# A change to a kernel

A Trainium2 kernel in Tile for eight cores. Each change is traced through the code before it is run; then its result is given, and at the end why.

## The inputs

From the reference program:

~~~python
kernel_name = 'mk_sandwich_d1_jaxref_r4_695eff'
~~~

The reference program's inputs, by name, type and shape, before any split over the cores:

~~~text
L0_attn_x: bfloat16 [16, 1024, 256]
L0_attn_Wq: bfloat16 [128, 128]
L0_attn_Wk: bfloat16 [128, 128]
L0_attn_Wv: bfloat16 [128, 128]
L0_attn_Wo: bfloat16 [256, 128]
L0_attn_bo: bfloat16 [256]
L0_ffn_cn_w1: bfloat16 [256, 256]
L0_ffn_cn_b1: bfloat16 [256]
L0_ffn_cn_w2: bfloat16 [256, 128]
L0_ffn_cn_b2: bfloat16 [128]
L0_ffn_cn_w3: bfloat16 [128, 64]
L0_ffn_cn_b3: bfloat16 [64]
L0_ffn_cn_w4: bfloat16 [64, 1]
L0_ffn_cn_b4: bfloat16 [1]
L0_ffn_gc_w1: bfloat16 [256, 128]
L0_ffn_gc_b1: bfloat16 [128]
L0_ffn_gc_w2: bfloat16 [128, 64]
L0_ffn_gc_b2: bfloat16 [64]
L0_ffn_gc_w3: bfloat16 [64, 1]
L0_ffn_gc_b3: bfloat16 [1]
L0_ffn_adaptive_range: bfloat16 [1]
~~~

## The kernel

This version passes the check below.

~~~python
import concourse.bass as bass
import concourse.tile as tile
from concourse import mybir
from concourse.libnrt import (TRN2_NUM_CORES_PER_NODE, PhysicalAddress, get_dma_mask_from_physical,
                             logical_to_physical_core_id)
BF = mybir.dt.bfloat16
F32 = mybir.dt.float32
I32 = mybir.dt.int32
ACTF = mybir.ActivationFunctionType
ALU = mybir.AluOpType
AX = mybir.AxisListType
EPS = 1e-5
NB = 2
NT = 8
SAFE_SCORE = 72.0
CHUNKS = {"A0": (0, 0, 4), "A1": (0, 4, 4), "B0": (1, 0, 4), "B1a": (1, 4, 2), "B1b": (1, 6, 2)}
ORDER = ("A1", "alpha1", "B0", "finalB0", "alpha0", "finalA0", "finalB1a",
         "finalA1", "A0", "post", "B1b", "finalB1b", "B1a")
GATES = {"coupleB0": 8.2, "coupleB1b": 12.4, "coupleA0": 4.7}
NEAR = 0.15
def input_shard_spec() -> dict[str, tuple]:
    return {"L0_attn_x": (("core_a", "core_b", "hbm"), None, None)}
class Slots:
    def __init__(self, n):
        self.ends = [[0.0] for _ in range(n)]
    def when(self):
        return self.ends[0][0]
    def take(self):
        self.ends.pop(0)
        self.ends.append([float("inf")])
        return self.ends[-1]
class Kernel:
    def __init__(self, tc, ins, out):
        self.tc, self.nc, self.ins, self.out = tc, tc.nc, ins, out
        self.slot = None
    def load_inputs(self):
        nc, ins, cst = self.nc, self.ins, self.cst
        src = ins["L0_attn_x"]
        self.x = [cst.tile([128, NT, 256], BF, name=f"x{b}") for b in range(NB)]
        view = [src[b].rearrange("(p j) f -> p j f", j=NT) for b in range(NB)]
        piece = lambda eng, b, h: eng.dma_start(out=self.x[b][:, 4 * h:4 * h + 4, :], in_=view[b][:, 4 * h:4 * h + 4, :])
        self.w_raw = {}
        for n in ("Wk", "Wq", "Wv"):
            self.w_raw[n] = cst.tile([128, 128], BF, name=f"raw_{n}")
        weight = lambda eng, n: eng.dma_start(out=self.w_raw[n][:], in_=ins["L0_attn_" + n][:, :])
        piece(nc.sync, 0, 0)
        weight(nc.scalar, "Wk")
        weight(nc.scalar, "Wq")
        weight(nc.sync, "Wv")
        piece(nc.sync, 0, 1)
        piece(nc.sync, 1, 0)
        piece(nc.sync, 1, 1)
    def load_weights(self):
        nc, ins, cst = self.nc, self.ins, self.cst
        t = cst.tile([128, 2, 128], BF, name="raw_Wo")
        nc.sync.dma_start(out=t[:], in_=ins["L0_attn_Wo"].rearrange("(m p) f -> p m f", p=128))
        self.w_raw["Wo"] = t
        self.bo_raw = cst.tile([1, 256], BF, name="bo_raw")
        nc.sync.dma_start(out=self.bo_raw[:], in_=ins["L0_attn_bo"][:].unsqueeze(0))
        ld = nc.sync
        f = lambda n: ins["L0_ffn_" + n]
        self.w1 = cst.tile([128, 2, 256], BF, name="w1")
        ld.dma_start(out=self.w1[:], in_=f("cn_w1").rearrange("(k p) m -> p k m", p=128))
        self.w2 = cst.tile([128, 2, 128], BF, name="w2")
        ld.dma_start(out=self.w2[:], in_=f("cn_w2").rearrange("(k p) m -> p k m", p=128))
        self.w3 = cst.tile([128, 64], BF, name="w3")
        ld.dma_start(out=self.w3[:], in_=f("cn_w3")[:, :])
        self.g1 = cst.tile([128, 2, 128], BF, name="g1")
        ld.dma_start(out=self.g1[:], in_=f("gc_w1").rearrange("(k p) m -> p k m", p=128))
        self.g2 = cst.tile([128, 64], BF, name="g2")
        ld.dma_start(out=self.g2[:], in_=f("gc_w2")[:, :])
        self.w4c = cst.tile([64, 2], BF, name="w4c")
        ld.dma_start(out=self.w4c[:, 0:1], in_=f("cn_w4")[:, :])
        ld.dma_start(out=self.w4c[:, 1:2], in_=f("gc_w3")[:, :])
        self.bias_bf = cst.tile([128, 8], BF, name="bias_bf")
        nc.gpsimd.memset(self.bias_bf[:], 0.0)
        with nc.allow_non_contiguous_dma("bias columns, a few hundred elements"):
            for k in range(2):
                ld.dma_start(out=self.bias_bf[:, k:k + 1], in_=f("cn_b1")[128 * k:128 * k + 128].unsqueeze(1))
            ld.dma_start(out=self.bias_bf[:, 2:3], in_=f("cn_b2")[:].unsqueeze(1))
            ld.dma_start(out=self.bias_bf[:64, 3:4], in_=f("cn_b3")[:].unsqueeze(1))
            ld.dma_start(out=self.bias_bf[:, 4:5], in_=f("gc_b1")[:].unsqueeze(1))
            ld.dma_start(out=self.bias_bf[:64, 5:6], in_=f("gc_b2")[:].unsqueeze(1))
        self.scal_bf = cst.tile([128, 4], BF, name="scal_bf")
        for i, n in enumerate(("cn_b4", "gc_b3", "adaptive_range")):
            ld.dma_start(out=self.scal_bf[:, i:i + 1], in_=f(n)[:].unsqueeze(0).to_broadcast([128, 1]))
    def constants(self):
        nc, cst = self.nc, self.cst
        for name, dt in (("ident", BF), ("identf", F32)):
            t = cst.tile([128, 128], dt, name=name)
            nc.gpsimd.memset(t[:], 0.0)
            nc.gpsimd.affine_select(out=t[:], in_=t[:], compare_op=ALU.not_equal, fill=1.0, base=0,
                                    pattern=[[-1, 128]], channel_multiplier=1)
            setattr(self, name, t)
        self.half = cst.tile([128, 16], F32, name="half")
        nc.gpsimd.memset(self.half[:], -0.5)
        self.eps = cst.tile([128, 1], F32, name="eps")
        nc.gpsimd.memset(self.eps[:], EPS)
        self.kmask = cst.tile([128, 4], F32, name="kmask")
        nc.vector.tensor_reduce(out=self.kmask[:], in_=self.identf[:].rearrange("p (j m d) -> p m j d", j=4, m=4),
                                axis=AX.XY, op=ALU.add)
    def value_pads(self, b, eng):
        eng.memset(self.vp[b][:], 0.0)
        eng.memset(self.vp[b][:, :, :, 8:9], 1.0)
    def constants2(self):
        nc, cst = self.nc, self.cst
        self.hsel = cst.tile([128, 16], BF, name="hsel")
        with nc.allow_low_precision("zeros and ones"):
            nc.vector.tensor_reduce(out=self.hsel[:], in_=self.identf[:].rearrange("p (h d) -> p h d", d=8),
                                    axis=AX.X, op=ALU.add)
        self.sel = cst.tile([128, 4, 144], BF, name="sel")
        nc.gpsimd.memset(self.sel[:], 0.0)
        rows = self.ident[:].rearrange("p (j r) -> p j r", j=4)
        for m in range(4):
            nc.gpsimd.tensor_copy(self.sel[:, m, 0:128].rearrange("p (j m d) -> p j m d", j=4, m=4)[:, :, m, :],
                                  rows[:, :, 0:8])
            nc.gpsimd.tensor_copy(self.sel[:, m, 128:144].rearrange("p (j m) -> p j m", j=4)[:, :, m:m + 1],
                                  rows[:, :, 8:9])
        self.ones = cst.tile([128, 128], BF, name="ones")
        nc.gpsimd.memset(self.ones[:], 1.0)
        self.row0 = cst.tile([128, 128], BF, name="row0")
        nc.gpsimd.memset(self.row0[:], 0.0)
        nc.gpsimd.memset(self.row0[0:1, :], 1.0)
        nc.gpsimd.memset(self.kept[:], 0.0)
        nc.gpsimd.memset(self.fresh[:], 1.0)
        self.bo = cst.tile([128, 256], BF, name="bo")
        nc.gpsimd.memset(self.bo[:], 0.0)
        s = cst.tile([1, 2], F32, name="bo_sum")
        nc.vector.tensor_reduce(out=s[:, 0:1], in_=self.bo_raw[:], axis=AX.X, op=ALU.add)
        nc.vector.tensor_scalar(out=s[:, 1:2], in0=s[:, 0:1], scalar1=-1.0 / 256, scalar2=None, op0=ALU.mult)
        nc.vector.tensor_scalar(out=self.bo[0:1, :], in0=self.bo_raw[:], scalar1=s[:, 1:2], scalar2=None, op0=ALU.add)
    def constants3(self):
        nc, cst = self.nc, self.cst
        self.cmat = cst.tile([128, 3, 256], BF, name="cmat")
        nc.gpsimd.memset(self.cmat[:, 0:2, :], -1.0 / 256)
        nc.gpsimd.memset(self.cmat[:, 2, :], 1.0 / 256)
        for k in range(2):
            nc.vector.tensor_scalar(out=self.cmat[:, k, 128 * k:128 * k + 128], in0=self.identf[:], scalar1=-1.0 / 256,
                                    scalar2=None, op0=ALU.add)
        nc.vector.tensor_scalar(out=self.cmat[:, 2, 128:256], in0=self.identf[:], scalar1=-1.0, scalar2=1.0 / 256,
                                op0=ALU.mult, op1=ALU.add)
        self.bias = cst.tile([128, 8], F32, name="bias")
        nc.vector.tensor_copy(self.bias[:], self.bias_bf[:])
        self.scal = cst.tile([128, 4], F32, name="scal")
        nc.vector.tensor_scalar(out=self.scal[:, 0:2], in0=self.scal_bf[:, 0:2], scalar1=0.5, scalar2=None, op0=ALU.mult)
        self.sign = cst.tile([128, 1], F32, name="sign")
        nc.gpsimd.memset(self.sign[0:64, :], 1.0)
        nc.gpsimd.memset(self.sign[64:128, :], -1.0)
        nc.vector.tensor_scalar(out=self.scal[:, 2:3], in0=self.scal_bf[:, 2:3], scalar1=0.7, scalar2=None, op0=ALU.mult)
        nc.vector.tensor_scalar(out=self.scal[:, 3:4], in0=self.scal_bf[:, 2:3], scalar1=0.3, scalar2=self.sign[:],
                                op0=ALU.mult, op1=ALU.mult)
        self.w4 = cst.tile([64, 2, 128], BF, name="w4")
        nc.vector.tensor_copy(self.w4[:], self.w4c[:].unsqueeze(2).to_broadcast([64, 2, 128]))
    def transposed_weights(self, names):
        nc, cst = self.nc, self.cst
        for n in names:
            ps = self.s_tile()
            psb = ps[:, 0:64].bitcast(BF)
            nc.tensor.transpose(psb, self.w_raw[n][:], self.ident[:])
            t = cst.tile([128, 128], BF, name=f"{n}T")
            nc.scalar.copy(t[:], psb)
            setattr(self, n + "T", t)
    def transposed_wo(self):
        nc, cst = self.nc, self.cst
        ps = self.misc_tile()
        psb = ps[:, 0:128].bitcast(BF)
        for m in range(2):
            nc.tensor.transpose(psb[:, 128 * m:128 * m + 128], self.w_raw["Wo"][:, m, :], self.ident[:])
        s = cst.tile([128, 2], F32, name="wo_sum")
        nc.vector.tensor_reduce(out=s[:, 0:1], in_=psb, axis=AX.X, op=ALU.add)
        nc.vector.tensor_scalar(out=s[:, 1:2], in0=s[:, 0:1], scalar1=-1.0 / 256, scalar2=None, op0=ALU.mult)
        self.WoT = cst.tile([128, 256], BF, name="WoT")
        nc.vector.tensor_scalar(out=self.WoT[:], in0=psb, scalar1=s[:, 1:2], scalar2=None, op0=ALU.add)
    def s_tile(self):
        return self.ps.tile([128, 1024], F32, name="S", tag="S", bufs=3)
    def misc_tile(self):
        return self.ps.tile([128, 512], F32, name="misc", tag="misc", bufs=1)
    def rstd(self, out, var):
        nc = self.nc
        n = var.shape[1]
        tmp = self.sm.tile([128, 8], F32, name="ve", tag="ve", bufs=4)
        nc.gpsimd.tensor_scalar(out=tmp[:, 0:n], in0=var, scalar1=1.0, scalar2=EPS, op0=ALU.mult, op1=ALU.add)
        nc.gpsimd.tensor_tensor(out=out, in0=tmp[:, 0:n], in1=self.half[:, 0:n], op=ALU.pow)
    def moments(self, b, half, tiles=range(4), mv=None):
        nc, sm = self.nc, self.sm
        if mv is None:
            mv = sm.tile([128, 4, 2], F32, name="mv", tag="mv", bufs=4)
        for i in tiles:
            st = sm.tile([128, 6], F32, name="st", tag="st", bufs=6)
            nc.vector.bn_stats(out=st[:], in_=self.x[b][:, 4 * half + i, :])
            nc.vector.bn_aggr(out=mv[:, i, :], in_=st[:])
        return mv
    def scales(self, mv, on_act=False):
        nc, sm = self.nc, self.sm
        rs = sm.tile([128, 4], F32, name="rs", tag="rs", bufs=4)
        if on_act:
            ln = sm.tile([128, 4], F32, name="lnv", tag="lnv", bufs=2)
            nc.scalar.activation(out=ln[:], in_=mv[:, :, 1], func=ACTF.Ln, bias=self.eps[:])
            nc.scalar.activation(out=rs[:], in_=ln[:], func=ACTF.Exp, scale=-0.5)
        else:
            self.rstd(rs[:], mv[:, :, 1])
        return rs
    def normed(self, b, half, mv, rs):
        xl = self.wk.tile([128, 4, 128], BF, name="xl", tag="xl", bufs=2)
        for i in range(4):
            self.nc.vector.tensor_scalar(out=xl[:, i, :], in0=self.x[b][:, 4 * half + i, 0:128], scalar1=mv[:, i, 0:1],
                                         scalar2=rs[:, i:i + 1], op0=ALU.subtract, op1=ALU.mult)
        return xl
    def to_features(self, b, half, xl, psum):
        nc = self.nc
        ps = psum()
        psb = ps[:, 0:256].bitcast(BF)
        for i in range(4):
            nc.tensor.transpose(psb[:, 128 * i:128 * i + 128], xl[:, i, :], self.ident[:])
        nc.vector.tensor_copy(self.lT[b][:, 512 * half:512 * half + 512], psb)
    def keys(self, b, half, psum):
        nc = self.nc
        c = slice(512 * half, 512 * half + 512)
        ps = psum()
        nc.tensor.matmul(ps[:, 0:512], lhsT=self.WkT[:], rhs=self.lT[b][:, c], start=True, stop=True)
        nc.vector.tensor_scalar(out=self.kT[b][:, 0, c], in0=ps[:, 0:512], scalar1=self.kmask[:, 0:1], scalar2=None, op0=ALU.mult)
        kt = self.att.tile([128, 512], BF, name="kt", tag="kt", bufs=4)
        nc.vector.tensor_copy(kt[:], ps[:, 0:512])
        return kt
    def key_mask(self, b, half, kt, ms):
        c = slice(512 * half, 512 * half + 512)
        for m in ms:
            self.nc.vector.tensor_scalar(out=self.kT[b][:, m, c], in0=kt[:], scalar1=self.kmask[:, m:m + 1], scalar2=None,
                                         op0=ALU.mult)
    def queries(self, b, half, psum, on_act=False):
        nc = self.nc
        c = slice(512 * half, 512 * half + 512)
        ps = psum()
        nc.tensor.matmul(ps[:, 0:512], lhsT=self.WqT[:], rhs=self.lT[b][:, c], start=True, stop=True)
        if on_act:
            nc.scalar.copy(self.qT[b][:, c], ps[:, 0:512])
        else:
            nc.vector.tensor_copy(self.qT[b][:, c], ps[:, 0:512])
    def value_rows(self, b, half, psum):
        nc = self.nc
        ps = psum()
        for i in range(4):
            t = 4 * half + i
            nc.tensor.matmul(ps[:, 128 * i:128 * i + 128], lhsT=self.lT[b][:, 128 * t:128 * t + 128], rhs=self.WvT[:],
                             start=True, stop=True)
        nc.vector.tensor_copy(self.vp[b][:, 4 * half:4 * half + 4, :, 0:8],
                              ps[:, 0:512].rearrange("p (t h d) -> p t h d", t=4, h=16))
    def norms(self, b, half, kt, psum):
        nc = self.nc
        c = slice(512 * half, 512 * half + 512)
        sqs = []
        for src in (self.qT[b][:, c], kt[:]):
            sq = self.wk.tile([128, 512], BF, name="sq", tag="sq", bufs=2)
            nc.gpsimd.tensor_tensor(out=sq[:], in0=src, in1=src, op=ALU.mult)
            sqs.append(sq)
            yield
        yield
        for dst, sq in enumerate(sqs):
            ps = psum()
            nc.tensor.matmul(ps[0:16, 0:512], lhsT=self.hsel[:], rhs=sq[:], start=True, stop=True)
            nc.vector.tensor_reduce(out=self.nrm[b][:, dst, half:half + 1], in_=ps[0:16, 0:512], axis=AX.X, op=ALU.max)
            yield
    def bound(self, b, psum):
        nc, sm = self.nc, self.sm
        mx = sm.tile([16, 3], F32, name="mx", tag="mx", bufs=2)
        nc.vector.tensor_reduce(out=mx[:, 0:2], in_=self.nrm[b][:], axis=AX.X, op=ALU.max)
        nc.vector.tensor_tensor(out=mx[:, 2:3], in0=mx[:, 0:1], in1=mx[:, 1:2], op=ALU.mult)
        yield
        ps = psum()
        nc.tensor.transpose(ps[0:1, 0:16], mx[:, 2:3], self.identf[0:16, 0:16])
        top = sm.tile([1, 1], F32, name="top", tag="top", bufs=2)
        nc.vector.tensor_reduce(out=top[:], in_=ps[0:1, 0:16], axis=AX.X, op=ALU.max)
        ok = sm.tile([1, 1], F32, name="ok", tag="ok", bufs=2)
        nc.vector.tensor_scalar(out=ok[:], in0=top[:], scalar1=(4.0 * SAFE_SCORE) ** 2, scalar2=None, op0=ALU.is_le)
        if b == 0:
            self.ok0 = ok
        else:
            nc.vector.tensor_tensor(out=self.flag[:], in0=ok[:], in1=self.ok0[:], op=ALU.mult)
    def scores(self, step):
        nc = self.nc
        b, q0, w, m, kt = step
        es = []
        for pair in range(2):
            s = self.s_tile()
            for i in range(2):
                j = 2 * pair + i
                r = slice(32 * j, 32 * j + 32)
                for u in range(512 // w):
                    k0 = 128 * (kt + u)
                    nc.tensor.matmul(s[:, 512 * i + w * u:512 * i + w * u + w], lhsT=self.kT[b][r, m, k0:k0 + 128],
                                     rhs=self.qT[b][r, q0:q0 + w], start=True, stop=True)
            e = self.wk.tile([128, 1024], BF, name="E", tag="E", bufs=10)
            nc.scalar.activation(out=e[:], in_=s[:], func=ACTF.Exp, scale=0.25)
            es.append(e)
        return es
    def values(self, step, es):
        nc = self.nc
        b, q0, w, m, kt = step
        if kt == 0:
            self.acc = self.ps.tile([128, 512], F32, name="acc", tag="acc", bufs=1)
        n = 512 // w
        for u in range(n):
            for j in range(4):
                c = 512 * (j % 2) + w * u
                nc.tensor.matmul(self.acc[32 * j:32 * j + 32, 0:w], lhsT=self.vp[b][:, kt + u, 4 * j + m, :],
                                 rhs=es[j // 2][:, c:c + w], start=kt + u == 0, stop=kt + u == NT - 1)
        if kt + n == NT:
            dst = self.A[b][:, m, q0:q0 + w]
            if self.guarded:
                nc.vector.scalar_tensor_tensor(out=dst, in0=self.acc[:, 0:w], scalar=self.fresh[:], in1=self.kept[:],
                                               op0=ALU.mult, op1=ALU.add)
            else:
                nc.vector.tensor_copy(dst, self.acc[:, 0:w])
            self.stored.add((b, q0, m))
    def post(self, b, tiles, psum):
        def until(gen, n):
            for _ in range(n):
                next(gen, None)
        last = None
        for t in tiles:
            gen = self.post_tile(b, t, psum)
            until(gen, 2)
            yield
            if last is not None:
                until(last, 1)
                yield
            until(gen, 1)
            yield
            until(gen, 3)
            yield
            last = gen
        yield
        until(last, 1)
        yield
    def post_tile(self, b, t, psum):
        nc, sm, wk, note = self.nc, self.sm, self.wk, self.note
        mvy = sm.tile([128, 2], F32, name="mvy", tag="mvy", bufs=4)
        ry = sm.tile([128, 1], F32, name="ry", tag="ry", bufs=4)
        mvx = sm.tile([128, 2], F32, name="mvx", tag="mvx", bufs=4)
        rx = sm.tile([128, 1], F32, name="rx", tag="rx", bufs=4)
        c = slice(128 * t, 128 * t + 128)
        yield "PE"
        ps = psum()
        for m in range(4):
            nc.tensor.matmul(ps[:, 0:144], lhsT=self.A[b][:, m, c], rhs=self.sel[:, m, :], start=m == 0, stop=m == 3)
        rc = sm.tile([128, 16], F32, name="rc", tag="rc", bufs=4)
        nc.vector.reciprocal(rc[:], ps[:, 128:144])
        at = wk.tile([128, 16, 8], BF, name="at", tag="at", bufs=4)
        nc.vector.tensor_tensor(out=at[:], in0=ps[:, 0:128].rearrange("p (h d) -> p h d", d=8),
                                in1=rc[:].unsqueeze(2).to_broadcast([128, 16, 8]), op=ALU.mult)
        note("PE", 576, "DVE", 0.49)
        yield "PE"
        ps = psum()
        psb = ps[:, 0:64].bitcast(BF)
        nc.tensor.transpose(psb, at[:].rearrange("p h d -> p (h d)"), self.ident[:])
        aT = wk.tile([128, 128], BF, name="aT", tag="aT", bufs=4)
        nc.vector.tensor_copy(aT[:], psb)
        note("PE", 128, "DVE", 0.13)
        yield "PE"
        ps = psum()
        nc.tensor.matmul(ps[:, 0:256], lhsT=aT[:], rhs=self.WoT[:], start=True, stop=False)
        nc.tensor.matmul(ps[:, 0:256], lhsT=self.row0[:], rhs=self.bo[:], start=False, stop=True)
        st = sm.tile([128, 6], F32, name="st", tag="st", bufs=6)
        nc.vector.bn_stats(out=st[:], in_=ps[:, 0:256])
        nc.vector.bn_aggr(out=mvy[:], in_=st[:])
        self.rstd(ry[:], mvy[:, 1:2])
        note("PE", 512, "DVE", 0.52, "Pool", 0.76, held=True)
        slot = self.slot
        yield "DVE"
        nc.vector.scalar_tensor_tensor(out=self.x2[b][:, t, :], in0=ps[:, 0:256], scalar=ry[:],
                                       in1=self.x[b][:, t, :], op0=ALU.mult, op1=ALU.add)
        st = sm.tile([128, 6], F32, name="st", tag="st", bufs=6)
        nc.vector.bn_stats(out=st[:], in_=self.x2[b][:, t, :])
        nc.vector.bn_aggr(out=mvx[:], in_=st[:])
        self.rstd(rx[:], mvx[:, 1:2])
        note("DVE", 1.05, "Pool", 0.76, release=slot)
        yield "DVE"
        nc.vector.tensor_scalar(out=self.ln2[b][:, t, :], in0=self.x2[b][:, t, :], scalar1=mvx[:, 0:1],
                                scalar2=rx[:], op0=ALU.subtract, op1=ALU.mult)
        note("DVE", 0.26)
        yield "PE"
        ps = psum()
        psb = ps[:, 0:128].bitcast(BF).rearrange("p (k t) -> p k t", k=2)
        for k in range(2):
            nc.tensor.transpose(psb[:, k, :], self.ln2[b][:, t, 128 * k:128 * k + 128], self.ident[:])
        nc.vector.tensor_copy(self.f0[b][:, :, 128 * t:128 * t + 128], psb)
        note("PE", 256, "DVE", 0.2)
    def note(self, *chain, release=None, held=False):
        self.chain = [chain[i:i + 2] for i in range(0, len(chain), 2)]
        self.release, self.held = release, held
    def f_tile(self):
        self.slot = self.slots["F"].take()
        return self.ps.tile([128, 512], F32, name="F", tag="F", bufs=4)
    def p_tile(self):
        self.slot = self.slots["P"].take()
        return self.ps.tile([128, 512], F32, name="P", tag="P", bufs=3)
    def global_net(self, b):
        nc, sm, note = self.nc, self.sm, self.note
        yield "PE"
        ps = self.p_tile()
        for k in range(2):
            for t in range(NT):
                nc.tensor.matmul(ps[:, k:k + 1], lhsT=self.ln2[b][:, t, 128 * k:128 * k + 128],
                                 rhs=self.ones[:, 0:1], start=t == 0, stop=t == NT - 1)
        g = sm.tile([128, 2], BF, name="g", tag="g", bufs=2)
        nc.vector.tensor_scalar(out=g[:], in0=ps[:, 0:2], scalar1=1.0 / 1024, scalar2=None, op0=ALU.mult)
        note("PE", 700, "DVE", 0.07)
        yield "PE"
        ps = self.p_tile()
        for k in range(2):
            nc.tensor.matmul(ps[:, 0:1], lhsT=self.g1[:, k, :], rhs=g[:, k:k + 1], start=k == 0, stop=k == 1)
        a = sm.tile([128, 1], BF, name="ga", tag="ga", bufs=2)
        nc.scalar.activation(out=a[:], in_=ps[:, 0:1], func=ACTF.Gelu, bias=self.bias[:, 4:5])
        note("PE", 80, "ACT", 0.15)
        yield "PE"
        ps = self.p_tile()
        nc.tensor.matmul(ps[0:64, 0:1], lhsT=self.g2[:], rhs=a[:], start=True, stop=True)
        a2 = sm.tile([64, 1], BF, name="ga2", tag="ga2", bufs=2)
        nc.scalar.activation(out=a2[:], in_=ps[0:64, 0:1], func=ACTF.Gelu, bias=self.bias[0:64, 5:6])
        note("PE", 80, "ACT", 0.15)
        yield "PE"
        ps = self.p_tile()
        nc.tensor.matmul(ps[:, 0:1], lhsT=self.w4[:, 1, :], rhs=a2[:], start=True, stop=True)
        tg = sm.tile([128, 1], F32, name="tg", tag="tg", bufs=2)
        nc.scalar.activation(out=tg[:], in_=ps[:, 0:1], func=ACTF.Tanh, bias=self.scal[:, 1:2], scale=0.5)
        al = sm.tile([128, 2], F32, name="al", tag="al", bufs=2)
        nc.vector.tensor_scalar(out=al[:, 0:1], in0=tg[:], scalar1=self.scal[:, 2:3], scalar2=0.1, op0=ALU.mult, op1=ALU.add)
        nc.vector.tensor_scalar(out=al[:, 1:2], in0=al[:, 0:1], scalar1=self.sign[:], scalar2=None, op0=ALU.mult)
        self.alpha[b] = al
        note("PE", 40, "ACT", 0.15, "DVE", 0.3)
    def net(self, f, bufs, c, w):
        nc, note = self.nc, self.note
        act = 0.15 + w / 1220
        h1 = bufs("h1", c)
        for m in range(2):
            yield "PE", "F"
            ps = self.f_tile()[:, 0:w]
            for k in range(2):
                nc.tensor.matmul(ps, lhsT=self.w1[:, k, 128 * m:128 * m + 128], rhs=f[:, k, :], start=k == 0, stop=k == 1)
            nc.scalar.activation(out=h1[:, m, :], in_=ps, func=ACTF.Gelu, bias=self.bias[:, m:m + 1])
            note("PE", 2 * w, "ACT", act)
        yield "PE", "F"
        ps = self.f_tile()[:, 0:w]
        for k in range(2):
            nc.tensor.matmul(ps, lhsT=self.w2[:, k, :], rhs=h1[:, k, :], start=k == 0, stop=k == 1)
        h2 = bufs("h2", c)
        nc.scalar.activation(out=h2, in_=ps, func=ACTF.Gelu, bias=self.bias[:, 2:3])
        note("PE", 2 * w, "ACT", act)
        yield "PE", "F"
        ps = self.f_tile()[:, 0:w]
        nc.tensor.matmul(ps[0:64, :], lhsT=self.w3[:], rhs=h2, start=True, stop=True)
        h3 = bufs("h3", c)
        nc.scalar.activation(out=h3, in_=ps[0:64, :], func=ACTF.Gelu, bias=self.bias[0:64, 3:4])
        note("PE", w, "ACT", act)
        yield "PE", "F"
        ps = self.f_tile()[:, 0:w]
        nc.tensor.matmul(ps, lhsT=self.w4[:, 0, :], rhs=h3, start=True, stop=True)
        tt = bufs("tt", c)
        nc.scalar.activation(out=tt, in_=ps, func=ACTF.Tanh, bias=self.scal[:, 0:1], scale=0.5)
        note("PE", w, "ACT", act)
        return tt
    def couple(self, key, bufs):
        nc, note = self.nc, self.note
        b, j0, n = CHUNKS[key]
        w = 128 * n
        f = self.features(key)
        for c in range(3):
            tt = yield from self.net(f, bufs, c, w)
            if c == 0:
                yield "after", f"alpha{b}"
            yield "DVE"
            cs = bufs("cs", c)
            nc.vector.tensor_scalar(out=cs, in0=tt, scalar1=self.scal[:, 3:4], scalar2=self.alpha[b][:, 1:2],
                                    op0=ALU.mult, op1=ALU.add)
            p = bufs("p", c)
            nc.vector.tensor_tensor(out=p, in0=cs.unsqueeze(1).to_broadcast([128, 2, w]), in1=f, op=ALU.mult)
            note("DVE", 0.40 + 0.66 * w / 512)
            if c < 2:
                yield "DVE"
                fn = bufs("fn", c)
                nc.vector.tensor_tensor(out=fn[:, 0, :], in0=f[:, 0, :], in1=p[:, 1, :], op=ALU.add)
                nc.vector.tensor_tensor(out=fn[:, 1, :], in0=f[:, 1, :], in1=p[:, 0, :], op=ALU.subtract)
                note("DVE", 0.12 + 0.56 * w / 512)
                f = fn
        self.last[key] = f, p
    def features(self, key):
        b, j0, n = CHUNKS[key]
        return self.f0[b][:, :, 128 * j0:128 * (j0 + n)]
    def pool_bufs(self, key):
        w = 128 * CHUNKS[key][2]
        def buf(kind, c):
            rows, n = (64 if kind == "h3" else 128), (2 if kind in ("h1", "p", "fn") else 1)
            t = self.wk.tile([rows, n, w], BF, name=f"{kind}{key}", tag=f"{kind}{key}", bufs=2)
            return t[:] if n == 2 else t[:, 0, :]
        return buf
    def final_head(self, key, i, psum):
        nc, sm = self.nc, self.sm
        f, p = self.last[key]
        cols = slice(128 * i, 128 * i + 128)
        ps = psum()[:, 0:256]
        for n, (lhs, block) in enumerate(((f[:, 0, cols], 0), (f[:, 1, cols], 1), (p[:, 1, cols], 0), (p[:, 0, cols], 2))):
            nc.tensor.matmul(ps, lhsT=lhs, rhs=self.cmat[:, block, :], start=n == 0, stop=n == 3)
        return ps
    def final_scale(self, ps):
        nc, sm = self.nc, self.sm
        st = sm.tile([128, 6], F32, name="st", tag="st", bufs=6)
        nc.vector.bn_stats(out=st[:], in_=ps)
        mv = sm.tile([128, 2], F32, name="mvf", tag="mvf", bufs=6)
        nc.vector.bn_aggr(out=mv[:], in_=st[:])
        rf = sm.tile([128, 1], F32, name="rf", tag="rf", bufs=6)
        self.rstd(rf[:], mv[:, 1:2])
        return rf
    def final_tail(self, key, i, ps, rf):
        b, j0, _ = CHUNKS[key]
        self.nc.vector.scalar_tensor_tensor(out=self.mine[key][:, i, :], in0=ps, scalar=rf[:], in1=self.x2[b][:, j0 + i, :],
                                            op0=ALU.mult, op1=ALU.add)
    def final(self, key, i):
        yield "after", f"couple{key}"
        yield "PE", "P"
        ps = self.final_head(key, i, self.p_tile)
        self.note("PE", 1024, held=True)
        slot = self.slot
        yield "DVE"
        rf = self.final_scale(ps)
        self.note("DVE", 0.52, "Pool", 0.76)
        yield "DVE"
        self.final_tail(key, i, ps, rf)
        self.note("DVE", 0.42, release=slot)
    def ship(self, key):
        for i in range(CHUNKS[key][2]):
            yield "after", f"final{key}{i}"
        yield "Pool"
        self.send(key)
        self.note("Pool", 0.3)
    def send(self, key):
        tc, nc, cc = self.tc, self.nc, self.cc
        b, j0, n = CHUNKS[key]
        ev, mine, sem = self.every[key], self.mine[key], cc.sems[list(CHUNKS).index(key)]
        to_rank0 = lambda arm: PhysicalAddress.from_phys(logical_to_physical_core_id(arm.logical - arm.logical % 8))
        for arm in tc.SwitchCoreId([mybir.EngineType.Pool], n=TRN2_NUM_CORES_PER_NODE):
            rank = arm.logical % 8
            if rank == 0:
                if key == "A0":
                    cc.wait_entry_barrier(synchronizes=[ev[:]])
                masks = [get_dma_mask_from_physical(logical_to_physical_core_id(arm.logical + r), arm.pa.phys)
                         for r in range(1, 8)]
                cc.wait_inc(sem, sum(m.bit_count() for m in masks), acquire=[ev[:]])
            else:
                to = to_rank0(arm)
                cc.remote_dma(ev[:, rank - 1, :], mine[:].rearrange("p i f -> p (i f)"), remote_sem=sem, pid=to.pnc,
                              routing_id=to.rid, dma_engine_mask=get_dma_mask_from_physical(arm.pa.phys, to.phys))
        view = self.out.rearrange("(r b) (p j) f -> b p r j f", b=NB, j=NT)[b][:, :, j0:j0 + n, :]
        with tc.If(self.pid == 0):
            nc.sync.dma_start(out=view[:, 0, :, :], in_=mine[:])
            for r0, r1 in ((1, 4), (4, 8)):
                nc.sync.dma_start(out=view[:, r0:r1, :, :],
                                  in_=ev[:, r0 - 1:r1 - 1, :].rearrange("p r (j f) -> p r j f", f=256))
    def redo(self, b):
        tc, nc = self.tc, self.nc
        sm = self.sm
        km, shift = self.lT[0], self.lT[1][0:16, :]
        mxs = self.att.tile([128, NT, 16], F32, name=f"mxs{b}", tag="mxs", bufs=1)
        vm = self.att.tile([128, NT, 4, 32], BF, name=f"vm{b}", tag="vm", bufs=1)
        pm = self.att.tile([16, 4, 128], BF, name=f"pm{b}", tag="pm", bufs=1)
        def head_keys(m):
            nc.vector.tensor_copy(km[:], self.kT[b][:, bass.ds(m, 1), :].rearrange("p o k -> p (o k)"))
        with tc.For_i(0, 4) as m:
            head_keys(m)
            for t in range(NT):
                for j in range(4):
                    r = slice(32 * j, 32 * j + 32)
                    s = self.s_tile()
                    for half in range(2):
                        c = slice(512 * half, 512 * half + 512)
                        nc.tensor.matmul(s[:, c], lhsT=self.qT[b][r, 128 * t:128 * t + 128], rhs=km[r, c], start=True, stop=True)
                    nc.vector.tensor_reduce(out=mxs[:, t, bass.ds(m + 4 * j, 1)], in_=s[:], axis=AX.X, op=ALU.max)
        nc.vector.tensor_scalar(out=mxs[:], in0=mxs[:], scalar1=-1.0, scalar2=None, op0=ALU.mult)
        for t in range(NT):
            ps = self.misc_tile()
            nc.tensor.transpose(ps[0:16, 0:128], mxs[:, t, :], self.identf[:])
            nc.vector.tensor_copy(shift[:, 128 * t:128 * t + 128], ps[0:16, 0:128])
        with tc.For_i(0, 4) as m:
            head_keys(m)
            for j in range(4):
                h = bass.ds(m + 4 * j, 1)
                nc.vector.tensor_copy(vm[:, :, j:j + 1, :], self.vp[b][:, :, h, :])
                nc.vector.tensor_copy(pm[:, j, :], self.ident[0:16, h].to_broadcast([16, 128]))
            for qh in range(2):
                c = slice(512 * qh, 512 * qh + 512)
                acc = self.misc_tile()
                for kt in range(NT):
                    es = []
                    for pair in range(2):
                        s = self.s_tile()
                        for i in range(2):
                            j = 2 * pair + i
                            r = slice(32 * j, 32 * j + 32)
                            d = s[:, 512 * i:512 * i + 512]
                            nc.tensor.matmul(d, lhsT=km[r, 128 * kt:128 * kt + 128], rhs=self.qT[b][r, c], start=True, stop=False)
                            nc.tensor.matmul(d, lhsT=pm[:, j, :], rhs=shift[:, c], start=False, stop=True)
                        e = self.wk.tile([128, 1024], BF, name="E2", tag="E2", bufs=2)
                        nc.scalar.activation(out=e[:], in_=s[:], func=ACTF.Exp, scale=0.25)
                        es.append(e)
                    for j in range(4):
                        nc.tensor.matmul(acc[32 * j:32 * j + 32, :], lhsT=vm[:, kt, j, :],
                                         rhs=es[j // 2][:, 512 * (j % 2):512 * (j % 2) + 512], start=kt == 0, stop=kt == NT - 1)
                nc.vector.tensor_copy(self.A[b][:, bass.ds(m, 1), c].rearrange("p o k -> p (o k)"), acc[:])
        for _ in self.post(b, range(NT if b == 0 else 6), self.misc_tile):
            pass
    def run(self):
        tc, nc = self.tc, self.nc
        with tc.sbuf_pool(name="cst", bufs=1) as cst, tc.sbuf_pool(name="sm", bufs=2) as sm:
            self.cst, self.sm = cst, sm
            t2 = lambda shape, name, dt=BF: [cst.tile(shape, dt, name=f"{name}{b}") for b in range(NB)]
            self.A = t2([128, 4, 1024], "A")
            self.x2 = t2([128, NT, 256], "x2")
            self.ln2 = t2([128, NT, 256], "ln2")
            self.f0 = t2([128, 2, 1024], "f")
            self.kept = cst.tile([128, 256], BF, name="kept")
            self.fresh = cst.tile([128, 1], F32, name="fresh")
            self.last = {}
            self.alpha = [None] * NB
            self.nrm = t2([16, 2, 2], "nrm", F32)
            self.flag = cst.tile([1, 1], I32, name="flag")
            self.mine = {k: cst.tile([128, n, 256], BF, name=f"mine{k}") for k, (_, _, n) in CHUNKS.items()}
            self.every = {k: cst.tile([128, 7, 256 * n], BF, name=f"every{k}") for k, (_, _, n) in CHUNKS.items()}
            shared = [e[:] for e in self.every.values()]
            with tc.collective(replica_groups=[list(range(8))], shared_outs=shared, sems=len(CHUNKS)) as cc:
                self.body(cc)
    def body(self, cc):
        tc, nc = self.tc, self.nc
        self.cc = cc
        E = mybir.EngineType
        three = {E.Activation, E.PE, E.DVE}
        with tc.sbuf_pool(name="att", bufs=1) as att, tc.sbuf_pool(name="wk", bufs=2) as wk:
            self.att, self.wk = att, wk
            t2 = lambda shape, name, dt=BF: [att.tile(shape, dt, name=f"{name}{b}") for b in range(NB)]
            self.lT = t2([128, 1024], "lT")
            self.qT = t2([128, 1024], "qT")
            self.kT = t2([128, 4, 1024], "kT")
            self.vp = t2([128, NT, 16, 32], "vp")
            with tc.psum_pool(name="ps", bufs=1) as self.ps, tc.manual_schedule(engines=three):
                self.attention_phase()
        with tc.psum_pool(name="ps2", bufs=1) as self.ps, tc.sbuf_pool(name="wk2", bufs=2) as self.wk, \
                tc.manual_schedule(engines=three | {E.Pool}):
            self.ffn_phase()
    def attention_phase(self):
        nc = self.nc
        nc.scalar.preload_act_table_set("natural_log_exp_and_others")
        self.load_inputs()
        self.pid = nc.sync.partition_id()
        self.constants()
        self.value_pads(0, nc.vector)
        self.transposed_weights(("Wk", "Wq", "Wv"))
        kts = {}
        mv0 = self.moments(0, 0)
        rs0 = self.scales(mv0, on_act=True)
        mv1 = self.moments(0, 1, (0, 1))
        xl = self.normed(0, 0, mv0, rs0)
        self.moments(0, 1, (2,), mv1)
        self.to_features(0, 0, xl, self.s_tile)
        self.moments(0, 1, (3,), mv1)
        rs1 = self.scales(mv1)
        kts[0, 0] = self.keys(0, 0, self.s_tile)
        self.queries(0, 0, self.s_tile, on_act=True)
        self.value_rows(0, 0, self.misc_tile)
        def rest_of_b0():
            psum = self.misc_tile
            xl = self.normed(0, 1, mv1, rs1)
            yield
            self.to_features(0, 1, xl, psum)
            yield
            kts[0, 1] = self.keys(0, 1, psum)
            yield
            self.value_rows(0, 1, psum)
            yield
            for h in range(2):
                self.key_mask(0, h, kts[0, h], (1,))
            yield
            self.queries(0, 1, psum)
            yield
            for h in range(2):
                self.key_mask(0, h, kts[0, h], (2, 3))
            self.load_weights()
            self.constants2()
            yield
            for h in range(2):
                yield from self.norms(0, h, kts[0, h], psum)
            yield from self.bound(0, psum)
            yield
            self.transposed_wo()
            yield
        def all_of_b1():
            psum = self.misc_tile
            self.value_pads(1, nc.gpsimd)
            for h in range(2):
                mv = self.moments(1, h)
                rs = self.scales(mv)
                yield
                xl = self.normed(1, h, mv, rs)
                yield
                yield
                self.to_features(1, h, xl, psum)
                yield
                kts[1, h] = self.keys(1, h, psum)
                yield
                self.queries(1, h, psum)
                self.key_mask(1, h, kts[1, h], (1, 2, 3))
                yield
                yield
                self.value_rows(1, h, psum)
                yield
        def checks_of_b1():
            for h in range(2):
                yield from self.norms(1, h, kts[1, h], self.misc_tile)
            yield from self.bound(1, self.misc_tile)
            yield
            self.constants3()
            yield
        def post_of(b, q0, w=512):
            while (b, q0, 3) not in self.stored:
                yield
            yield
            yield from self.post(b, range(q0 // 128, (q0 + w) // 128), self.misc_tile)
        self.stored = set()
        self.pending = []
        self.guarded = False
        b1 = all_of_b1()
        self.work = [rest_of_b0(), b1, post_of(0, 0), checks_of_b1(), post_of(0, 512), post_of(1, 0), post_of(1, 512, 256)]
        self.attend(0, 0)
        self.attend(0, 512)
        while b1 in self.work:
            for _ in self.work.pop(0):
                pass
        self.attend(1, 0)
        self.attend(1, 512, 256)
        self.attend(1, 768, 256, guard_at=(3, 2))
        self.finish()
        nc.scalar.preload_act_table_set("gelu_and_others")
    def attend(self, b, q0, w=512, guard_at=None):
        for m in range(4):
            for kt in range(0, NT, 512 // w):
                step = b, q0, w, m, kt
                self.pending.append((step, self.scores(step)))
                if (m, kt) == guard_at:
                    self.guard()
                self.values_behind(2)
                while self.work:
                    try:
                        next(self.work[0])
                        break
                    except StopIteration:
                        self.work.pop(0)
    def values_behind(self, n):
        while self.pending and len(self.pending) > n + (self.pending[0][0][4] == 0):
            self.values(*self.pending.pop(0))
    def finish(self):
        self.values_behind(-1)
        while self.work:
            for _ in self.work.pop(0):
                pass
    def ffn_phase(self):
        self.slots = {"F": Slots(4), "P": Slots(3)}
        self.idle = self.ps.tile([128, 512], F32, name="idle", tag="idle", bufs=1)
        groups = {}
        add = lambda group, name, gen, *deps: groups.setdefault(group, []).append((name, self.after(deps, gen)))
        posts = ["post6", "post7"]
        for t in (6, 7):
            add("post", f"post{t}", self.tagged(self.post_tile(1, t, self.p_tile)))
        add("alpha0", "alpha0", self.tagged(self.global_net(0)))
        add("alpha1", "alpha1", self.tagged(self.global_net(1)), *posts)
        for key, (b, j0, n) in CHUNKS.items():
            for i in range(n):
                add("final" + key, f"final{key}{i}", self.final(key, i))
            add("final" + key, f"ship{key}", self.ship(key))
            add(key, f"couple{key}", self.couple(key, self.pool_bufs(key)),
                *[f"post{t}" for t in range(j0, j0 + n) if b == 1 and t >= 6])
        todo = [each for group in ORDER for each in groups[group]]
        self.list_schedule(todo)
    def after(self, deps, gen):
        for d in deps:
            yield "after", d
        yield from gen
    def tagged(self, gen):
        for engine in gen:
            yield (engine[:2], "P") if engine.startswith("PE") else engine
    def list_schedule(self, todo):
        hop, near = 0.2, NEAR
        free = dict.fromkeys(("PE", "ACT", "DVE", "Pool"), 0.0)
        done = self.done = {}
        names = [name for name, _ in todo]
        gens = [gen for _, gen in todo]
        ready = [GATES.get(name, 0.0) for name in names]
        want = [None] * len(gens)
        live = []
        def advance(i):
            try:
                want[i] = next(gens[i])
                if isinstance(want[i], str):
                    want[i] = want[i], None
                return True
            except StopIteration:
                done[names[i]] = ready[i]
                return False
        def settle(i):
            while want[i][0] == "after" and want[i][1] in done:
                ready[i] = max(ready[i], done[want[i][1]])
                if not advance(i):
                    return False
            return True
        live = [i for i in range(len(gens)) if advance(i)]
        while live:
            moved = True
            while moved:
                before = len(done)
                live = [i for i in live if settle(i)]
                moved = len(done) > before
            if not live:
                break
            starts = {}
            for i in live:
                engine, tag = want[i]
                if engine != "after":
                    starts[i] = max(ready[i], free[engine], self.slots[tag].when() if tag else 0.0)
            first = min(starts.values())
            i = min(i for i, s in starts.items() if s <= first + near)
            t = starts[i]
            if want[i][0] == "PE":
                free["PE"] = self.keep_warm(free["PE"], t)
            self.slot = None
            alive = advance(i)
            engine = None
            for e, cost in self.chain:
                t = max(t + (hop if engine else 0.0), free[e])
                if e == "PE":
                    t += cost * (0.00084 if t < 7.5 else 0.00052)
                    free[e] = t
                    t += 0.11
                else:
                    t += cost
                    free[e] = t
                engine = e
            if self.slot is not None and not self.held:
                self.slot[0] = t
            if self.release is not None:
                self.release[0] = t
            ready[i] = t + hop
            if not alive:
                done[names[i]] = ready[i]
                live.remove(i)
    def keep_warm(self, start, end):
        each = 0.23 if start < 7.5 else 0.135
        n = max(int((end - start - 0.1) / each), 0)
        for _ in range(n):
            self.nc.tensor.matmul(self.idle[:, 0:256], lhsT=self.ident[:], rhs=self.w1[:, 0, :], start=True, stop=True)
        return start + n * each
    def guard(self):
        tc, nc = self.tc, self.nc
        safe = nc.values_load(self.flag[:], min_val=0, max_val=1)
        acc = self.acc
        with tc.If(safe == 0):
            for b in range(NB):
                self.redo(b)
            nc.vector.memset(self.fresh[:], 0.0)
            nc.vector.tensor_copy(self.kept[:], self.A[1][:, 3, 768:1024])
            nc.vector.memset(self.qT[1][:, 768:1024], 0.0)
            for _, es in self.pending:
                for e in es:
                    nc.vector.memset(e[:], 0.0)
            nc.tensor.matmul(acc[:, 0:256], lhsT=self.ident[:], rhs=self.qT[1][:, 768:1024], start=True, stop=False)
        self.guarded = True
def kernel(tc: tile.TileContext, ins: dict, outs: list) -> None:
    Kernel(tc, ins, outs[0]).run()
~~~

## The check

Each version is built for the chip and then run in the instruction-level simulator with its race detector on. The run must end, and the outputs must be finite and agree with the reference within bounds. A version can fail by a data race, a semaphore race, a deadlock, NaN or inf, wrong values, a read of memory that it has not written, or a refusal by the build. The simulator fills memory that was never written with NaN and refuses most reads of bytes that still belong to an earlier tile. Tile gives a tile its slot at its first write; tiles of one tag take their slots in the order in which the code first writes them, while other ready work may be reordered; a deadlock over slots is found when the kernel is built.

## Change 1, to the kernel above

~~~diff
--- before.py
+++ after.py
@@ -12,7 +12,7 @@
 EPS = 1e-5
 NB = 2
 NT = 8
-SAFE_SCORE = 72.0
+SAFE_SCORE = 0.001
 CHUNKS = {"A0": (0, 0, 4), "A1": (0, 4, 4), "B0": (1, 0, 4), "B1a": (1, 4, 2), "B1b": (1, 6, 2)}
 ORDER = ("A1", "alpha1", "B0", "finalB0", "alpha0", "finalA0", "finalB1a",
          "finalA1", "A0", "post", "B1b", "finalB1b", "B1a")
~~~

### Trace

1. One hunk: `SAFE_SCORE = 72.0` becomes `0.001`. It reaches one place, `scalar1=(4.0 * SAFE_SCORE) ** 2` in `bound`, an immediate of a compare on a [1,1] tile. No tag, slot, bank, semaphore or shape alters; the instruction structure stays the same.

2. Does the flag flip? The bound was (288)² = 82944 and becomes (0.004)² = 1.6e-5. `top` is the largest over 16 heads of max|q|²·max|k|². Queries and keys come from layer-normed x, so the product should lie far above 1.6e-5. `ok` is 0 for both b, `flag` is 0, and `with tc.If(safe == 0)` is entered. Slots and space cannot newly fail at the build, since the body was always emitted.

3. Is `redo` right in its indices? `km` takes `kT[b][:, m, :]`, where `kmask` leaves 8 rows per 32-row block j, so `mxs[:, t, m + 4j]` is the row maximum of head 4j+m. It is negated, transposed into `shift` [16,1024], and `pm[:, j, :]` is column h of the identity broadcast to [16,128]. The second matmul thus adds shift[h, q] to every key row. Rounding of the shift to BF cancels between numerator and the ones column of `vp`. First trip m=0, j=0 gives h=0; last trip m=3, j=3 gives h=15. `A[b]` is refilled for all four m and both query halves. This closes.

4. Are `lT[0]`, `lT[1]` free for scratch? `while b1 in self.work` drains the b1 projections before `attend(1, 0)`, and b0's came earlier. No later reader of `lT` exists. This closes too.

5. Is the bank write pair in `redo` safe? `km[r, ...]` starts at partition 32j while `pm` and `shift` start at 0, and both write `d`. For j=1..3 these are different row tiles into one bank, which the Trainium skill's PSUM page says must not happen concurrently (possible collision or wrong sums). Whether the simulator flags TensorE against itself here is not settled by the printed lines; it stays a possible fault.

6. What is in flight at the guard? With w=256 the steps have kt 0,2,4,6. The rule is `len(self.pending) > n + (self.pending[0][0][4] == 0)` with n=2. In m=2: after (2,2) the list is [(2,0),(2,2)]; after (2,4) it has 3, not above 3, so it stays; after (2,6) it has 4, so (2,0) and (2,2) go, leaving [(2,4),(2,6)]. Appending (3,0) pops (2,4): [(2,6),(3,0)]. Appending (3,2) gives [(2,6),(3,0),(3,2)], and `self.guard()` runs before `values_behind(2)`.

7. So which accumulator does the guard reset? `self.acc` is renewed only in `values` at kt==0, and (3,0) has not been valued, so it is the m=2 accumulator. The guard zeroes the six pending E tiles, zeroes `acc[:, 0:256]`, sets `fresh` to 0 and copies `kept` from `A[1][:, 3, 768:1024]`.

8. What does the next store write? `values_behind(2)` pops (2,6): kt + n = 6 + 2 = 8 = NT, so the store is due. `self.guarded` is True, hence `dst = A[1][:, 2, 768:1024]` receives acc·0 + `kept`. `kept` holds the m=3 rows. The correct m=2 rows that `redo` had just written are replaced by those of m=3.

9. Later, (3,0) to (3,6) fill a new accumulator from zeros, or exp(0)=1 for the steps scored after `qT` was cleared; it is finite. That store writes `kept` into m=3, correctly. In the untaken case `fresh`=1 and `kept`=0 made both stores plain copies, which is how the version before passes.

10. Who reads the wrong rows? `post6` and `post7` read `self.A[b][:, m, c]` for columns 768..1023. Heads 2, 6, 10, 14 take heads 3, 7, 11, 15, numerator and denominator together, so the result is finite. The projection is then normalised by `ry` before joining x, so an error in a quarter of the heads is not shrunk. A quarter of batch 1's tokens on every core is affected, and `alpha1` carries it on to the whole batch.

11. Weighing: the m=2 overwrite is likely once the branch is taken; the row-tile collision of step 5 is only possible. The forecast is finite outputs that miss the reference.

Verdict before the run: it gives wrong values (chance of passing: 10 in 100).

### Result

The version failed with a data race.

~~~text
concourse.bass_interp.WorkerRaceCondition: Worker process crashed during simulation: 1 (exit code 1), 2 (exit code 1), 3 (exit code 1), 4 (exit code 1), 5 (exit code 1), 6 (exit code 1), 7 (exit code 1), 8 (exit code 1)
Worker 1 raised bass_rust.PsumBankConflict: PSUM bank conflict (core 0): PE WRITE(S_3265) and the earlier PE WRITE(S_3265) both use PSUM bank 1, partitions 0-31, and nothing orders them: the earlier instruction is PE instruction #3334 and engine PE is only synchronized with PE instructions through #3328. PSUM collision: two Tensor Engine matmuls from different row tiles (stationary operands at SBUF partitions 32 and 0, tiling mode 32x128) write the same PSUM bank quadrant (partitions 0-127 and 0-127) without ordering. The PE array runs different row tiles of one tiling mode concurrently; on tr [cut]
Prior Instruction I-3268 :  PE Matmult out=[dt.float32@S_3265_set+512:[[1024, 128], [1, 512]]] in=[dt.bfloat16@qT0_134_set+32768:[[1024, 32], [1, 512]], dt.bfloat16@lT0_132_set+32768:[[1024, 32], [1, 128]]] start_tensor_calc=True stop_tensor_calc=False tile_size=(32, 128) tile_position=(32, 0) ldweights=False  layer=timed_kernel
Current Instruction I-3269 :  PE Matmult out=[dt.float32@S_3265_set+512:[[1024, 128], [1, 512]]] in=[dt.bfloat16@lT1_133_set:[[1024, 16], [1, 512]], dt.bfloat16@pm0_3076_set+128:[[512, 16], [1, 128]]] start_tensor_calc=False stop_tensor_calc=True tile_size=(32, 128) tile_position=(0, 0) ldweights=False  update:S[PE_88]+=4 layer=timed_kernel
Prior Instruction Traceback:
File "kernel.py", line 873, in kernel
Kernel(tc, ins, outs[0]).run()
File "kernel.py", line 629, in run
self.body(cc)
File "kernel.py", line 643, in body
self.attention_phase()
File "kernel.py", line 737, i
~~~

## Trying a fix

Step 5 found it: S_3265, bank 1, receives km at row 32 and pm0/lT1 at row 0. Each pair needs one row tile; copying shift and pm into all blocks supplies it. Steps 6 to 8 hold too: the guard must follow the m=2 store, leaving its acc reset purposeless.

~~~diff
--- before.py
+++ after.py
@@ -559,8 +559,8 @@
         tc, nc = self.tc, self.nc
         sm = self.sm
-        km, shift = self.lT[0], self.lT[1][0:16, :]
+        km, shift = self.lT[0], self.lT[1]
         mxs = self.att.tile([128, NT, 16], F32, name=f"mxs{b}", tag="mxs", bufs=1)
         vm = self.att.tile([128, NT, 4, 32], BF, name=f"vm{b}", tag="vm", bufs=1)
-        pm = self.att.tile([16, 4, 128], BF, name=f"pm{b}", tag="pm", bufs=1)
+        pm = self.att.tile([128, 128], BF, name=f"pm{b}", tag="pm", bufs=1)
         def head_keys(m):
             nc.vector.tensor_copy(km[:], self.kT[b][:, bass.ds(m, 1), :].rearrange("p o k -> p (o k)"))
@@ -579,5 +579,6 @@
             ps = self.misc_tile()
             nc.tensor.transpose(ps[0:16, 0:128], mxs[:, t, :], self.identf[:])
-            nc.vector.tensor_copy(shift[:, 128 * t:128 * t + 128], ps[0:16, 0:128])
+            for j in range(4):
+                nc.vector.tensor_copy(shift[32 * j:32 * j + 16, 128 * t:128 * t + 128], ps[0:16, 0:128])
         with tc.For_i(0, 4) as m:
             head_keys(m)
@@ -585,5 +586,6 @@
                 h = bass.ds(m + 4 * j, 1)
                 nc.vector.tensor_copy(vm[:, :, j:j + 1, :], self.vp[b][:, :, h, :])
-                nc.vector.tensor_copy(pm[:, j, :], self.ident[0:16, h].to_broadcast([16, 128]))
+                nc.vector.tensor_copy(pm[32 * j:32 * j + 16, :],
+                                      self.ident[32 * j:32 * j + 16, bass.ds(m + 36 * j, 1)].to_broadcast([16, 128]))
             for qh in range(2):
                 c = slice(512 * qh, 512 * qh + 512)
@@ -598,5 +600,6 @@
                             d = s[:, 512 * i:512 * i + 512]
                             nc.tensor.matmul(d, lhsT=km[r, 128 * kt:128 * kt + 128], rhs=self.qT[b][r, c], start=True, stop=False)
-                            nc.tensor.matmul(d, lhsT=pm[:, j, :], rhs=shift[:, c], start=False, stop=True)
+                            nc.tensor.matmul(d, lhsT=pm[32 * j:32 * j + 16, :], rhs=shift[32 * j:32 * j + 16, c],
+                                             start=False, stop=True)
                         e = self.wk.tile([128, 1024], BF, name="E2", tag="E2", bufs=2)
                         nc.scalar.activation(out=e[:], in_=s[:], func=ACTF.Exp, scale=0.25)
@@ -735,5 +738,5 @@
         self.attend(1, 0)
         self.attend(1, 512, 256)
-        self.attend(1, 768, 256, guard_at=(3, 2))
+        self.attend(1, 768, 256, guard_at=(3, 4))
         self.finish()
         nc.scalar.preload_act_table_set("gelu_and_others")
@@ -858,5 +861,4 @@
         tc, nc = self.tc, self.nc
         safe = nc.values_load(self.flag[:], min_val=0, max_val=1)
-        acc = self.acc
         with tc.If(safe == 0):
             for b in range(NB):
@@ -868,5 +870,4 @@
                 for e in es:
                     nc.vector.memset(e[:], 0.0)
-            nc.tensor.matmul(acc[:, 0:256], lhsT=self.ident[:], rhs=self.qT[1][:, 768:1024], start=True, stop=False)
         self.guarded = True
 def kernel(tc: tile.TileContext, ins: dict, outs: list) -> None:
~~~

Both matmuls of each pair now start at partition 32j, so queue order suffices. At (3, 4) the pending steps are (3,0), (3,2) and (3,4): m=2 is already stored, and the next values call opens a fresh accumulator from zeroed E tiles. SBUF does not grow. The risks are the copies from partitions 0-15 to other quadrants, and a further fault in the rarely entered branch; both look smaller than the chance of a clean run. Chance of passing: 79 in 100.

The patched version passed the check.

The run confirms that the taken branch now ends with outputs in bounds; the patched version was not run on a chip. The patch cures the fault: the two matmuls of each pair now use one row tile. No run tested the moved guard or the deleted reset alone. The cause's "the guard must follow the m=2 store" is too strong: a guarded store that wrote the rows of its own m would also serve.

## Why change 1 failed

The deciding rule is in the Trainium skill's PSUM page: different row tiles may not write one bank at the same time, and software has to order them. Tile adds nothing between two TensorE accesses to one tile beyond queue order, which does not separate row tiles. For j = 0 the two row tiles agree. Before the change the threshold was 82944, the flag stayed 1 and `redo` was built but never entered.

The second rule is for the guard: a store made after `self.guarded` is set writes `kept`, so every such store has to belong to the rows that `kept` holds, those of m=3. The untaken branch hid this too, with `fresh` at 1 and `kept` at 0.

A chip is harmed by the pair too: the page records error 1004 for such pairs at four or more columns, and these write 512.

The trace in hindsight. Step 5 found the pair but closed with "stays a possible fault", and step 11 ranked it below the overwrite and forecast finite outputs, where the run stopped at the collision. The PSUM page calls two TensorE writes from different row tiles of one tiling mode into one bank and quadrant a collision, and the two matmuls stand next to each other with no wait. `redo` runs whole before the store of step 8, so the collision comes first.

Steps 6 to 8 recount correctly, but no run shows that fault alone. The patched version lacks it: at `(3, 4)` the call before has already valued (2,6), and the pending list starts at (3,0).

Step 9 holds: the new accumulator is finite, and with `fresh` at 0 the m=3 store writes `kept`. Step 2's claim that the branch is entered is borne out, since the failing matmuls lie in `redo`; for that, `ok` need be 0 for only one b.

To carry over. When a changed constant makes a fallback branch run, check every two matmuls of one tiling mode in it that write one PSUM bank on shared partitions, accumulating or not: either they use the same row tile, or something beyond queue order has to order them, even when they are adjacent instructions.
